# A change to a kernel

A Trainium2 kernel in raw Bass. Each change is traced through the code before it is run; then its result is given, and at the end why.

## The inputs

The reference program's inputs, by name, type and shape:

~~~text
L0_attn_x: float32 [16, 1024, 256]
L0_attn_Wq: float32 [256, 256]
L0_attn_bq: float32 [256]
L0_attn_Wk: float32 [256, 256]
L0_attn_Wv: float32 [256, 256]
L0_attn_bv: float32 [256]
L0_attn_Wo: float32 [256, 256]
L0_attn_bo: float32 [256]
L0_attn_lna_w: float32 [256]
L0_attn_lnc_w: float32 [16]
L0_attn_lnd_w: float32 [16]
L0_attn_Wlq: float32 [16, 16]
L0_attn_blq: float32 [16]
L0_attn_Wlk: float32 [16, 16]
L0_attn_blk: float32 [16]
L0_attn_Wlv: float32 [16, 16]
L0_attn_blv: float32 [16]
L0_attn_temp: float32 []
L0_attn_threshold: float32 []
L0_attn_factor: float32 []
L0_ffn_W: float32 [256, 256]
L0_ffn_b: float32 [256]
L0_ffn_lora_down: float32 [4, 100]
L0_ffn_lora_up: float32 [50, 4]
L0_ffn_down_aux: float32 [100, 256]
L0_ffn_up_aux: float32 [256, 50]
L1_attn_q_w: float32 [256, 256]
L1_attn_q_b: float32 [256]
L1_attn_kv_w: float32 [256, 512]
L1_attn_kv_b: float32 [512]
L1_attn_o_w: float32 [256, 256]
L1_attn_o_b: float32 [256]
L1_ffn_W_r: float32 [256, 256]
L1_ffn_W_k: float32 [256, 256]
L1_ffn_W_v: float32 [256, 256]
L1_ffn_mu_r: float32 [256]
L1_ffn_mu_k: float32 [256]
~~~

## The kernel

This version passes the check below. Parts that the changes do not touch are left out, as marked.

~~~python
import concourse.bass as bass
from concourse import mybir
from contextlib import ExitStack
FP32 = mybir.dt.float32
BF16 = mybir.dt.bfloat16
FP32R = mybir.dt.float32r
ALU = mybir.AluOpType
ACT = mybir.ActivationFunctionType
AX = mybir.AxisListType
P = 128
B, T, D = 16, 1024, 256
NH, HD = 16, 16
DC = D // P
E0 = 16
RT = B * E0 // P
BPT = P // E0
HPC = P // HD
MS = 512
TPM = MS // P
STEPS = B * T // MS
GH = 4
NG = NH // GH
QT = T // P
# ... lines 24 to 34 stand in the diff
    def __init__(self, eng, sem, base=0):
        self.eng, self.sem, self.base, self.n = eng, sem, base, 0
    def __call__(self, ins):
        self.n += 1
        ins.then_inc(self.sem, 1)
        self.eng.wait_ge(self.sem, self.base + self.n)
def prepare(nc, a, scr):
    ctx = ExitStack()
    with ctx:
        def sb(name, shape, dt=FP32):
            return ctx.enter_context(nc.sbuf_tensor(name, shape, dt))
        def sem(name):
            return ctx.enter_context(nc.semaphore(name))
        NC = B * DC
        W = NC * E0
        ROUNDS = 3
        ident = sb("p_ident", [P, P])
        ones = sb("p_ones", [P, P])
# ... lines 53 to 97 left out
        smax = sb("p_smax", [P, NC])
        ssum = sb("p_ssum", [P, NC])
# ... lines 100 to 105 stand in the diff
        b_raw, b_turned, b_dif, b_o = pair[1], pair[2], bank[5], bank[1]
        b_dev = b_mean
# ... lines 108 to 118 left out
        s_mean_pe, s_cen, s_sq, s_var_pe, s_ve, s_rstd, s_wide, s_dev_pe, s_nrm = (
            [sem(f"p_{w}_{n}") for n in "qk"]
# ... lines 121 to 125 left out
        s_raw_pe = sem("p_raw_pe")
        s_raw = [sem("p_raw_dve"), sem("p_raw_act")]
# ... lines 128 to 133 stand in the diff
        whole = lambda bk: bk[:, 0:RT * D].rearrange("p (r n) -> p r n", r=RT)
# ... lines 135 to 150 left out
        def _(sp):
            for b in range(B):
                at = b % BPT * E0
                if b % 2 == 0:
                    sp.dma_start(x[at:at + E0, b // BPT, :], a["x"][b, 0:E0, :]).then_inc(s_xin, 16)
            for dst, src in first_sp:
# ... lines 157 to 167 stand in the diff
            pool.memset(neghalf[:, :, :], -0.5).then_inc(s_const, 1)
# ... lines 169 to 182 left out
            for it in range(ROUNDS):
# ... lines 184 to 189 stand in the diff
            avgm = avg[:, :, :].rearrange("p h d -> p (h d)")
# ... lines 191 to 202 left out
            def variance(n, it):
                pe.wait_ge(s_sq[n], it + 1)
                for c in range(W // P):
                    mm = pe.matmul(b_var[n][:, c * HPC:(c + 1) * HPC], sq[n][:, c * P:(c + 1) * P], avgh[:, :],
                                   start=True, stop=True)
                mm.then_inc(s_var_pe[n], 1)
            def deviation(n, it):
                pe.wait_ge(s_wide[n], it + 1)
                for c in range(W // P):
                    mm = pe.transpose(b_dev[n][:, c * P:(c + 1) * P],
                                      wide[n][:, c, :, :].rearrange("p h d -> p (h d)"), ident[:, :])
                mm.then_inc(s_dev_pe[n], 1)
            def products(rows, spread):
                for c in range(NC):
                    at = 32 * (c % 4)
                    mm = pe.matmul(b_raw[at:at + 32, c // 4 * P:(c // 4 + 1) * P], rows[:, c * E0:c * E0 + 2 * E0],
                                   spread[:, c, :, :].rearrange("p h n -> p (h n)"), start=True, stop=True)
                return mm
            def turn_back(copied):
                for half in range(2):
                    pe.wait_ge(s_raw[half], copied)
                for c in range(NC // 4):
                    mm = pe.transpose(b_turned[:, c * P:(c + 1) * P], raw[:, c // 4, c % 4 * P:(c % 4 + 1) * P], ident[:, :])
# ... lines 226 to 228 left out
            for k in range(DC):
                for r in range(RT):
                    at = (k * RT + r) * P
                    mm = pe.transpose(b_x[:, at:at + P], xn[:, r, k * P:(k + 1) * P], ident[:, :])
# ... lines 233 to 236 left out
            for n in (1, 0, 2):
                for k in range(DC):
                    for c in range(DC):
                        mm = pe.matmul(b_lat[n][:, k * RT * P:(k + 1) * RT * P], wqkv[:, n, c, k * P:(k + 1) * P],
# ... lines 241 to 502 left out
def project(nc, a, scr):
    ctx = ExitStack()
    with ctx:
        def sb(name, shape, dt=FP32):
            return ctx.enter_context(nc.sbuf_tensor(name, shape, dt))
        def sem(name):
            return ctx.enter_context(nc.semaphore(name))
        ident = sb("j_ident", [P, P])
# ... lines 511 to 534 left out
        x1s = [sb(f"j_x1s{i}", [P, DC, MS], FP32R) for i in range(2)]
        mix = sb("j_mix", [P, 2, DC, MS])
# ... lines 537 to 543 stand in the diff
        ksq = [sb(f"j_ksq{i}", [P, DC, MS], FP32R) for i in range(2)]
# ... lines 545 to 547 left out
        bank = [ctx.enter_context(nc.psum_tensor(f"j_b{i}", [P, 2 * 512], FP32)) for i in range(4)]
        s_w = sem("j_weights")
        s_set = sem("j_set")
# ... lines 551 to 561 left out
        s_wh = sem("j_w_hi_done")
# ... lines 563 to 570 stand in the diff
        s_kv, s_ffn, s_xo, s_res = sem("j_kv_pe"), sem("j_ffn_ready"), sem("j_xo_ready"), sem("j_res_ready")
        s_q_out, s_k_out = sem("j_q_stored"), [sem(f"j_k_stored{i}") for i in range(2)]
# ... lines 573 to 575 left out
        s_xbias = sem("j_xbias")
# ... lines 577 to 583 stand in the diff
        every = lambda t, n=TPM: t.rearrange("p (o n) -> p o n", o=1).to_broadcast([P, n, D])
        block = ctx.enter_context(nc.Block())
        lo = [(ident[:, :], a["ident"])]
        stage = [full[:, i // DC, i % DC, :].rearrange("p (k n) -> p k n", k=DC) for i in range(4)]
        stage += [rest[:, i // DC, i % DC, :].rearrange("p (k n) -> p k n", k=DC) for i in range(3)]
        lo += [(stage[i], src.rearrange("(k p) n -> p k n", p=P)) for i, src in enumerate(
            (scr["w0"], a["q_w"], a["kv_w"][:, 0:D], a["kv_w"][:, D:2 * D], a["WrT"], a["WkkT"], a["WvvT"]))]
# ... lines 591 to 598 left out
        def _(sp):
            sp.dma_start(x[:, 0, :, :], xt[0]).then_inc(s_x[0], 16)
            for dst, src in lo[1::2]:
                sp.dma_start(dst, src).then_inc(s_w, 16)
            sp.dma_start(x[:, 1, :, :], xt[1]).then_inc(s_x[1], 16)
# ... lines 604 to 611 stand in the diff
                sp.dma_start(res_d[m], res[:, half, :, :]).then_inc(s_res_out[half], 16)
            def step(b, half, first, more):
# ... lines 614 to 624 left out
                store_parts(0, 0, b, half, m + 1, s_q_out)
            step(0, 0, True, True)
            step(0, 1, False, True)
            with sp.Fori(1, B - 1) as b:
                for half in range(2):
                    step(b, half, False, True)
# ... lines 631 to 639 stand in the diff
        def _(pe):
            def turn(bk, src):
                for k in range(DC):
                    for t in range(TPM):
                        at = k * MS + t * P
                        mm = pe.transpose(bk[:, at:at + P], src[:, t, k * P:(k + 1) * P], ident[:, :])
                return mm
            TERMS = [(k, x, y) for k in range(DC) for x, y in ((0, 0), (0, 1), (1, 0))]
            def by_token(bk, src, weight):
                for t in range(TPM):
                    for n, (k, x, y) in enumerate(TERMS):
                        mm = pe.matmul(bk[:, t * D:(t + 1) * D], src[x][:, k, t * P:(t + 1) * P], weight[y][:, k, :],
                                       start=(n == 0), stop=(n == len(TERMS) - 1))
                return mm
            def by_dim(bk, src, weight):
                for c in range(DC):
                    for n, (k, y, x) in enumerate(TERMS):
                        mm = pe.matmul(bk[:, c * MS:(c + 1) * MS], weight[y][:, k, c * P:(c + 1) * P], src[x][:, k, :],
# ... lines 658 to 697 left out
            pe.wait_ge(s_set, N_SET)
# ... lines 699 to 708 left out
            step(STEPS - 2, 0, False, True)
            step(STEPS - 1, 1, False, False)
            pe.wait_ge(s_ksl, STEPS)
            by_token(bank[3], ksq, w["wvv"]).then_inc(s_kv, 1)
        @block.scalar
# ... lines 714 to 722 stand in the diff
                    act.wait_ge(s_kk if i == 1 else s_r, m)
                nc.scalar.copy(mixs[0][:, i, :, :], mix[:, i, :, :]).then_inc(s_mixh[i], 1)
            def step(m, b, half, first, more):
                own, other = bank[2 + half], bank[3 - half]
                act.wait_ge(s_t2, m + 1)
                nc.scalar.copy(x1s[0][:, :, :], chunks(bank[0]))
                nc.scalar.copy(x1T[:, half, :, 1:MS + 1], chunks(bank[0])).then_inc(s_x1T, 1)
                if more:
                    act.wait_ge(s_t1, m + 2)
                    act.wait_ge(s_f0, m + 1)
                    nc.scalar.copy(xT[0][:, :, :], chunks(bank[1])).then_inc(s_xT, 1)
                act.wait_ge(s_x1T, m + 1)
                if half == 1:
                    nc.scalar.copy(x1T[:, 1, :, 0:1], x1T[:, 0, :, MS:MS + 1]).then_inc(s_xmu, 1)
                for i in (1, 0):
                    if not first:
                        act.wait_ge(s_mixl[i], m)
# ... lines 740 to 752 stand in the diff
                i.then_inc(s_full[0], 1)
# ... lines 754 to 773 stand in the diff
                    act.wait_ge(s_ksq, m)
# ... lines 775 to 783 left out
                nc.scalar.activation(gate[:, :, :], rows(other), ACT.Tanh, scale=0.5).then_inc(s_tanh, 1)
            for dst, src in lo[0::2]:
                act.dma_start(dst, src).then_inc(s_w, 16)
            act.wait_ge(s_w, n_w)
            flat4 = lambda t: t.rearrange("p a k n -> p (a k n)")
            nc.scalar.copy(flat4(w_hi[:, 0:4, :, :]), flat4(full[:, :, :, :])).then_inc(s_wh, 1)
            nc.scalar.copy(flat4(w_hi[:, 4:6, :, :]), flat4(rest[:, :, :, :])[:, 0:2 * DC * D]).then_inc(s_wh, 1)
            nc.scalar.activation(w_hi[:, 6, :, :].rearrange("p k n -> p (k n)"),
                                 flat4(rest[:, :, :, :])[:, 2 * DC * D:3 * DC * D], ACT.Copy, scale=0.5).then_inc(s_wh, 1)
            act.wait_ge(s_set, N_SET)
            act.wait_ge(s_t1, 1)
            nc.scalar.copy(xT[0][:, :, :], chunks(bank[1])).then_inc(s_xT, 1)
            step(0, 0, 0, True, True)
            step(1, 0, 1, False, True)
            with act.Fori(1, B - 1) as b:
                for half in range(2):
# ... lines 800 to 806 stand in the diff
            STEP_LINKS, PRO_LINKS = 4, 6
# ... lines 808 to 821 left out
            def layer0(m, half, link, first=False, meanwhile=None):
# ... lines 823 to 826 left out
                V.tensor_tensor(x1[:, half, :, :], rows(bank[2 + half]), x[:, half, :, :], ALU.add).then_inc(s_x1, 1)
# ... lines 828 to 853 left out
            def step(m, b, half, base, more, norm):
                static = isinstance(m, int)
                first = static and m == 0
# ... lines 857 to 904 left out
            V.scalar_tensor_tensor(w_lo[:, 6, :, :].rearrange("p k n -> p (k n)"),
                                   flat4(rest[:, :, :, :])[:, 2 * DC * D:3 * DC * D], 0.5,
                                   w_hi[:, 6, :, :].rearrange("p k n -> p (k n)").bitcast(FP32),
                                   ALU.mult, ALU.subtract).then_inc(s_set, 1)
            V.tensor_scalar(qbias[:, :], qbias[:, :], HD ** -0.5, None, ALU.mult).then_inc(s_set, 1)
            V.tensor_scalar(omu[:, :, :], mu[:, :, :], -1.0, 1.0, ALU.mult, ALU.add).then_inc(s_set, 1)
            V.tensor_tensor(bias0[:, 0, :], bias0[:, 0, :], bias0[:, 1, :], ALU.add).then_inc(s_set, 1)
            dve.wait_ge(s_set, N_SET)
            dve.wait_ge(s_xT, 1)
            V.tensor_tensor(xT[1][:, :, :], chunks(bank[1]), xT[0][:, :, :].bitcast(FP32),
                            ALU.subtract).then_inc(s_xTl, 1)
# ... lines 916 to 927 left out
        def _(pool):
            pool.memset(neghalf[:, :], -0.5).then_inc(s_neg, 1)
            pool.memset(v[:, :, :, :, HD:VW], 1.0).then_inc(s_set, 1)
            pool.memset(x1T[:, 0, :, 0:1], 0.0).then_inc(s_set, 1)
# ... lines 932 to 937 left out
            def with_bias(m, b, half):
                pool.wait_ge(s_xn, m + 1)
                if half == 0:
                    pool.tensor_tensor(x[:, half, :, :], x[:, half, :, :], every(bias0[:, 0, :]), ALU.add).then_inc(s_xbias, 1)
                    pool.wait_ge(s_xbias, b + 1)
                    pool.wait_ge(s_att, 16 * (b + 1))
# ... lines 944 to 975 stand in the diff
                if norm:
# ... lines 977 to 979 left out
            pool.wait_ge(s_set, N_SET)
# ... lines 981 to 986 left out
            with pool.Fori(1, B - 1) as b:
                for half in range(2):
# ... lines 989 to 995 stand in the diff
    key_side = [(j, 0, P * j, half - P * j) for j in range(QT // 2)]
    key_side += [(j, 1, max(half, P * j), T - max(half, P * j)) for j in range(QT)]
    return key_side
KEY_QUADS = quads()
NQ = len(KEY_QUADS)
def per_bank(n):
    return 512 // n if n in (128, 256) else 1
def max_units():
# ... lines 1004 to 1008 left out
    for i in range(QT):
        for k0 in range(0, (i + 1) * P, 512):
            w = min(512, (i + 1) * P - k0)
            units += (packed if w <= 256 else wide)(i, k0, w)
    return units
# ... lines 1014 to 1029 stand in the diff
    out = []
    for t in range(GROUPS):
        b, g = divmod(t, NG)
        for x, (r, h0) in enumerate(PIECES):
            out.append((t + at[x], "exp", t, x))
        for r in range(NQ):
# ... lines 1036 to 1059 left out
def attend(nc, a, scr, out):
    ctx = ExitStack()
    with ctx:
        def sb(name, shape, dt=FP32):
            return ctx.enter_context(nc.sbuf_tensor(name, shape, dt))
        def sem(name):
            return ctx.enter_context(nc.semaphore(name))
        ident = sb("t_ident", [P, P])
# ... lines 1068 to 1084 stand in the diff
        yT = sb("t_yT", [P, DC, T])
        res = sb("t_res", [P, QT, D])
        o = sb("t_o", [P, QT, D])
# ... lines 1088 to 1094 stand in the diff
        s_qk = [sem(f"t_qk_in{g}") for g in range(NG)]
        s_vin = [sem(f"t_v_in{g}") for g in range(NG)]
        s_a = sem("t_a_pe")
        s_au = sem("t_a_used")
# ... lines 1099 to 1105 left out
        s_mp = sem("t_split_step")
        s_mw = sem("t_mrows_written")
        s_m = [sem(f"t_m_in{g}") for g in range(NG)]
        s_res = sem("t_res_in")
        s_out = sem("t_out_stored")
        PLAN = plan()
        SLOT = [e for e in PLAN if e[0] in ("max", "rows", "norm", "turn", "out")]
        number = {e: n for n, e in enumerate(SLOT)}
        used = [sum(e[0] != "turn" for e in SLOT[:n + 1]) for n in range(len(SLOT))]
# ... lines 1115 to 1166 stand in the diff
                    load_k(sp, b + 1, g)
                    load_v(b + 1, g)
                if what == "residual":
                    if t > 0:
                        sp.wait_ge(s_au, used[number["out", t - 1, 1]])
                    sp.dma_start(res[:, :, :], resd[t]).then_inc(s_res, 16)
                if what == "store":
                    sp.wait_ge(s_au, used[number["out", t, 1]])
                    sp.dma_start(outd[t], o[:, :, :]).then_inc(s_out, 16)
            sp.wait_ge(s_out, 16 * B)
        @block.tensor
        def _(pe):
            def free_slot(n):
# ... lines 1180 to 1183 left out
                else:
                    pe.wait_ge(s_au, used[n - 2])
            def largest(t, u, n):
                i, k0, w, parts = MAX_UNITS[u]
                b, g = divmod(t, NG)
# ... lines 1189 to 1211 stand in the diff
                for x in range(4):
                    mm = pe.transpose(apair[n % 2][:, 0, x * P:(x + 1) * P], yu[:, c, x * P:(x + 1) * P], ident[:, :])
                mm.then_inc(s_a, 1)
            def by_channel(b, k, n):
                pe.wait_ge(s_au, used[number["norm", NG * b + NG - 1, 1]])
                free_slot(n)
                for t in range(QT):
                    mm = pe.transpose(apair[n % 2][:, t // 4, t % 4 * P:(t % 4 + 1) * P],
                                      y[:, b % 2, t, k * P:(k + 1) * P], ident[:, :])
                mm.then_inc(s_a, 1)
            def projected(b, half, n):
                pe.wait_ge(s_at, DC * (b + 1))
                free_slot(n)
                for x in range(4):
                    t = 4 * half + x
                    for k in range(DC):
                        mm = pe.matmul(apair[n % 2][:, x // 2, x % 2 * D:(x % 2 + 1) * D], yT[:, k, t * P:(t + 1) * P],
# ... lines 1229 to 1248 stand in the diff
                b, g = divmod(t, NG)
# ... lines 1250 to 1257 left out
                for h in range(GH):
                    mm = pe.matmul(ybank[32 * h:32 * h + 32, q0 - 512 * c:q0 - 512 * c + w],
                                   v[g][:, j, h * VW:h * VW + 32], prob[:, (NQ * t + r) % 3, h, 0:w],
                                   start=(j == 0), stop=(j == (QT // 2 if c == 0 else QT) - 1))
                mm.then_inc(s_pv, 1)
            pe.wait_ge(s_c0, 16 * 4)
            pe.wait_ge(s_set, 5)
# ... lines 1265 to 1278 left out
                    weigh(t, x)
# ... lines 1280 to 1292 stand in the diff
                act.wait_ge(s_pv, NQ * t + (4 if c == 0 else NQ))
                if t > 0:
                    act.wait_ge(s_a, number["norm", t - 1, c] + 1)
                nc.scalar.copy(yu[:, c, :], ybank[:, :]).then_inc(s_yu, 1)
            def turned_y(b, k):
                n = number["turn", b, k]
# ... lines 1299 to 1309 stand in the diff
                if what == "exp":
                    exponent(t, x)
                elif what == "copy":
# ... lines 1313 to 1316 left out
        def _(dve):
            V = nc.vector
            def largest(t, u, n):
                i, k0, w, parts = MAX_UNITS[u]
                z, bk = t % 2, apair[n % 2]
                if u == 0 and t > 1:
                    dve.wait_ge(s_mp, SPLITS * (t - 1))
                dve.wait_ge(s_a, n + 1)
                if i < QT // 2:
                    dst = mx[:, z, :, :, i]
# ... lines 1327 to 1336 stand in the diff
                                    mx2[:, z, 0, :, :, :].rearrange("p s x i -> p (s x) i"),
                                    mx2[:, z, 1, :, :, :].rearrange("p s x i -> p (s x) i"), ALU.min).then_inc(s_mx, 1)
            def lifted(t, n):
# ... lines 1340 to 1346 stand in the diff
                piece = apair[n % 2][:, 0, :].rearrange("p (t h n) -> p t h n", t=4, h=GH)
                V.reciprocal(rec[:, c, :, :], piece[:, :, :, HD]).then_inc(s_mx, 1)
                dve.wait_ge(s_mx, done["norm", t, c])
                V.tensor_tensor(
                    y[:, b % 2, 4 * c:4 * c + 4, g * GH * HD:(g + 1) * GH * HD].rearrange("p t (h d) -> p t h d", d=HD),
                    piece[:, :, :, 0:HD],
                    rec[:, c, :, :].rearrange("p t (h o) -> p t h o", o=1).to_broadcast([P, 4, GH, HD]),
                    ALU.mult).then_inc(s_au, 1)
            def summed(b, half, n):
                dve.wait_ge(s_a, n + 1)
                if half == 0:
                    dve.wait_ge(s_res, 16 * (b + 1))
                    if b > 0:
                        dve.wait_ge(s_out, 16 * b)
                V.tensor_tensor(o[:, 4 * half:4 * half + 4, :].rearrange("p t n -> p (t n)"),
                                apair[n % 2][:, :, :].rearrange("p x n -> p (x n)"),
                                res[:, 4 * half:4 * half + 4, :].rearrange("p t n -> p (t n)"), ALU.add).then_inc(s_au, 1)
            dve.wait_ge(s_set, 4)
            for g in range(NG):
                i = V.memset(v[g][:, :, GH * VW:VPAD], 0.0)
            i.then_inc(s_set, 1)
            for what, t, x in PLAN:
                if what == "max":
                    largest(t, x, number[what, t, x])
                elif what == "rows":
# ... lines 1372 to 1375 left out
                    summed(t, x, number[what, t, x])
# ... lines 1377 to 1391 stand in the diff
                pool.affine_select(piece, piece, [[0, GH], [1, P]], ALU.is_ge, zero, base=0,
# ... lines 1393 to 1409 stand in the diff
                elif what == "split":
                    split(t)
def kernel(**inputs):
# ... lines 1413 to 1418 left out
        array = np.ascontiguousarray(array)
# ... lines 1420 to 1428 left out
    for name, of in turned.items():
        give(name, np.asarray(inputs[of]).T)
    for name, of in plain.items():
# ... lines 1432 to 1453 left out
    k_pos = np.stack([t - t % 8, t % 8, np.full(T, 8)]).astype(bf16)
    slope = np.broadcast_to(head[:, None] / NH, (NH, T))
    q_pos = np.stack([slope, slope, -head[:, None] * (t // P)[None, :]]).astype(bf16)
# ... lines 1457 to 1460 left out
        return nc.dram_tensor(name, shape, dt, kind="Internal").ap()
    scr = {"w0": scratch("scr_w0", (D, D)), "attn0": scratch("scr_attn0", (B * E0, D)),
           "qs": scratch("scr_q", (3, B, D, T), BF16), "ks": scratch("scr_k", (3, B, D, T), BF16),
           "v": scratch("scr_v", (B, T, NH * VW)), "res": scratch("scr_res", (B, T, D)),
           "m": scratch("scr_m", (NG, 3 * GH * QT, P), BF16)}
# ... lines 1466 to 1471 left out
~~~

## The check

Each version is built for the chip and then run in the instruction-level simulator with its race detector on. The run must end, and the outputs must be finite and agree with the reference within bounds. A version can fail by a data race, a semaphore race, a deadlock, NaN or inf, wrong values, a read of memory that it has not written, or a refusal by the build. The simulator fills memory that was never written with NaN and refuses most reads of bytes that still belong to an earlier tile.

## Change 1, to the kernel above

~~~diff
--- before.py
+++ after.py
@@ -24,11 +24,6 @@
 VW = HD + 1
 VPAD = GH * VW + 32 - VW
 NPOS = 3
-NSLOT = 6
-KA = NPOS + NSLOT * HD
-KB = KA + 3
-Q_PART = [0, 0, 0, 1, 1, 2]
-K_PART = [0, 1, 2, 0, 1, 0]
 EPS = 1e-5
 BIG = -1e30
 class Chain:
@@ -100,6 +95,8 @@
         ai = [sb(f"p_ai{i}", [P, W]) for i in range(ROUNDS)]
         dif = sb("p_dif", [P, W])
         dsum = sb("p_dsum", [P, 8])
+        pos = [sb(f"p_pos{i}", [P, NPOS * n * T // P], BF16) for i, n in enumerate((NH, GH))]
+        posf = [sb(f"p_posf{i}", [P, NPOS * n * T // P]) for i, n in enumerate((NH, GH))]
         pair = [ctx.enter_context(nc.psum_tensor(f"p_b{i}", [P, 1024], FP32)) for i in range(4)]
         bank = [pair[i // 2][:, i % 2 * 512:(i % 2 + 1) * 512] for i in range(8)]
         b_lora, b_x, b_lat, b_mean, b_var = bank[0], bank[1], bank[2:5], bank[5:7], bank[0:2]
@@ -128,6 +125,10 @@
         s_dif, s_dif_pe, s_conv, s_sel = (sem(f"p_{n}") for n in ("dif_ready", "dif_pe", "conv", "sel"))
         s_o_pe, s_o, s_out = sem("p_o_pe"), sem("p_o"), sem("p_stored")
         s_link = sem("p_dve_link")
+        s_pos = sem("p_positions")
+        scr["qpos"] = nc.dram_tensor("scr_qpos", (NPOS, NH, T), FP32, kind="Internal").ap()
+        scr["kpos"] = nc.dram_tensor("scr_kpos", (NPOS, GH, T), FP32, kind="Internal").ap()
+        flat_pos = lambda t: t.rearrange("a h (o n) -> (a h o) n", n=8).rearrange("(p m) n -> p (m n)", p=P)
         groups = lambda t: t.rearrange("p (c n) -> p c n", n=E0)
         turned = b_turned[:, :].rearrange("p (c n) -> p c n", n=2 * E0)[:, :, 0:E0]
         col = lambda t: t.rearrange("p (h o) -> p h o", o=1)
@@ -157,11 +158,16 @@
                 sp.dma_start(dst, src).then_inc(s_in, 16)
             for dst, src in late:
                 sp.dma_start(dst, src).then_inc(s_late, 16)
+            for i, name in enumerate(("q_pos", "k_pos")):
+                sp.dma_start(pos[i][:, :], flat_pos(a[name])).then_inc(s_pos, 16)
+            for i, name in enumerate(("qpos", "kpos")):
+                sp.wait_ge(s_pos, 32 + i + 1)
+                sp.dma_start(flat_pos(scr[name]), posf[i][:, :]).then_inc(s_out, 16)
             sp.wait_ge(s_lora, 3)
             sp.dma_start(scr["w0"].rearrange("(k p) n -> p k n", p=P), wt[:, :, :]).then_inc(s_out, 16)
             sp.wait_ge(s_o, 1)
             sp.dma_start(scr["attn0"].rearrange("(r p) n -> p r n", p=P), xn[:, :, :]).then_inc(s_out, 16)
-            sp.wait_ge(s_out, 32)
+            sp.wait_ge(s_out, 64)
         @block.gpsimd
         def _(pool):
             pool.memset(ones[:, :], 1.0).then_inc(s_const, 1)
@@ -184,6 +190,9 @@
                 power(0, it)
                 if it + 1 < ROUNDS:
                     power(1, it + 1)
+            pool.wait_ge(s_pos, 32)
+            for i in range(2):
+                pool.tensor_copy(posf[i][:, :], pos[i][:, :]).then_inc(s_pos, 1)
         @block.tensor
         def _(pe):
             bdm = bd[:, :, :, :].rearrange("p n h d -> p n (h d)")
@@ -537,7 +546,7 @@
         mixs = [sb(f"j_mixs{i}", [P, 2, DC, MS], FP32R) for i in range(2)]
         full = sb("j_full", [P, 2, DC, MS])
         rest = sb("j_rest", [P, 2, DC, MS])
-        part = sb("j_part", [P, 3, 3, DC, MS], BF16)
+        part = sb("j_part", [P, 3, 2, DC, MS], FP32R)
         v = sb("j_v", [P, 2, TPM, NH, VW])
         kact = sb("j_kact", [P, DC, MS])
         kfull = sb("j_kfull", [P, DC, MS])
@@ -563,8 +572,7 @@
         s_neg = sem("j_neghalf_set")
         s_q, s_full = sem("j_q_pe"), [sem("j_q_full"), sem("j_k_full")]
         s_k = sem("j_k_pe")
-        s_hi, s_res1 = [sem("j_q_hi"), sem("j_k_hi")], [sem("j_q_res1"), sem("j_k_res1")]
-        s_mid, s_lo = [sem("j_q_mid"), sem("j_k_mid")], [sem("j_q_lo"), sem("j_k_lo")]
+        s_hi, s_lo = [sem("j_q_hi"), sem("j_k_hi")], [sem("j_q_lo"), sem("j_k_lo")]
         s_v, s_vb = sem("j_v_pe"), sem("j_v_ready")
         s_kk, s_relu, s_ksq = sem("j_kk_pe"), sem("j_relu"), sem("j_ksq")
         s_r, s_tanh = sem("j_r_pe"), sem("j_tanh")
@@ -577,7 +585,9 @@
         xt = a["x"].rearrange("b (h t p) c -> (b h) p t c", p=P, t=TPM)
         res_d = scr["res"].rearrange("b (h t p) c -> (b h) p t c", p=P, t=TPM)
         v_d = scr["v"].rearrange("b (h t p) c -> (b h) p t c", p=P, t=TPM)
-        part_d = [scr[n].rearrange("s b (k p) t -> b s p k t", p=P) for n in ("qs", "ks")]
+        for n in ("qf", "kf"):
+            scr[n] = nc.dram_tensor("scr_" + n, (2, B, D, T), FP32, kind="Internal").ap()
+        part_d = [scr[n].rearrange("s b (k p) t -> b s p k t", p=P) for n in ("qf", "kf")]
         att_d = scr["attn0"].rearrange("(b t) n -> b t n", t=E0)
         rows = lambda bk: bk[:, :].rearrange("p (t n) -> p t n", t=TPM)
         chunks = lambda bk: bk[:, :].rearrange("p (k n) -> p k n", k=DC)
@@ -604,8 +614,9 @@
             sp.dma_start(att[:, :], att_d[0]).then_inc(s_att, 16)
             def store_parts(n, slot, b, half, done, s_out):
                 sp.wait_ge(s_lo[n], done)
-                for s in range(3):
-                    sp.dma_start(part_d[n][b, s][:, :, half * MS:(half + 1) * MS], part[:, slot, s, :, :]).then_inc(s_out, 16)
+                for s in range(2):
+                    sp.dma_start(part_d[n][b, s][:, :, half * MS:(half + 1) * MS],
+                                 part[:, slot, s, :, :].bitcast(FP32)).then_inc(s_out, 16)
             def store_late(m, b, half):
                 store_parts(1, 1 + half, b, half, m + 1, s_k_out[half])
                 sp.wait_ge(s_res, m + 1)
@@ -631,9 +642,9 @@
             for half in range(2):
                 step(B - 1, half, False, False)
             store_late(STEPS - 1, B - 1, 1)
-            sp.wait_ge(s_q_out, 48 * STEPS)
+            sp.wait_ge(s_q_out, 32 * STEPS)
             for n in range(2):
-                sp.wait_ge(s_k_out[n], 48 * B)
+                sp.wait_ge(s_k_out[n], 32 * B)
                 sp.wait_ge(s_v_out[n], 16 * B)
                 sp.wait_ge(s_res_out[n], 16 * B)
         @block.tensor
@@ -714,9 +725,6 @@
         def _(act):
             def high_part(n, slot):
                 nc.scalar.copy(part[:, slot, 0, :, :], full[:, n, :, :]).then_inc(s_hi[n], 1)
-            def middle_part(n, slot, m):
-                act.wait_ge(s_res1[n], m + 1)
-                nc.scalar.copy(part[:, slot, 1, :, :], rest[:, n, :, :]).then_inc(s_mid[n], 1)
             def mix_high(i, m, first):
                 act.wait_ge(s_mix[i], m + 1)
                 if not first:
@@ -740,13 +748,10 @@
                     for k in range(DC):
                         nc.scalar.activation(mix[:, i, k, :], x1T[:, half, k, 1:MS + 1], ACT.Copy,
                                              scale=mu[:, i, k:k + 1]).then_inc(s_xmu, 1)
-                if not first:
-                    middle_part(1, 2 - half, m - 1)
                 mix_high(1, m, first)
                 act.wait_ge(s_q, m + 1)
                 if not first:
-                    act.wait_ge(s_res1[0], m)
-                    act.wait_ge(s_hi[0], m)
+                    act.wait_ge(s_lo[0], m)
                 for k in range(DC):
                     i = nc.scalar.activation(full[:, 0, k, :], own[:, k * MS:(k + 1) * MS], ACT.Identity,
                                              bias=qbias[:, k:k + 1], scale=HD ** -0.5)
@@ -754,20 +759,18 @@
                 mix_high(0, m, first)
                 act.wait_ge(s_full[0], m + 1)
                 if not first:
-                    act.wait_ge(s_q_out, 48 * m)
+                    act.wait_ge(s_q_out, 32 * m)
                 high_part(0, 0)
                 act.wait_ge(s_k, m + 1)
                 if not first:
-                    act.wait_ge(s_res1[1], m)
-                    act.wait_ge(s_hi[1], m)
+                    act.wait_ge(s_lo[1], m)
                 for k in range(DC):
                     i = nc.scalar.activation(full[:, 1, k, :], bank[0][:, k * MS:(k + 1) * MS], ACT.Identity,
                                              bias=kbias[:, k:k + 1])
                 i.then_inc(s_full[1], 1)
-                middle_part(0, 0, m)
                 act.wait_ge(s_full[1], m + 1)
                 if not (isinstance(b, int) and b == 0):
-                    act.wait_ge(s_k_out[half], 48 * b)
+                    act.wait_ge(s_k_out[half], 32 * b)
                 high_part(1, 1 + half)
                 act.wait_ge(s_kk, m + 1)
                 if not first:
@@ -800,7 +803,6 @@
                     step(2 * b + half, b, half, False, True)
             step(STEPS - 2, B - 1, 0, False, True)
             step(STEPS - 1, B - 1, 1, False, False)
-            middle_part(1, 2, STEPS - 1)
         @block.vector
         def _(dve):
             V = nc.vector
@@ -944,32 +946,23 @@
                     pool.tensor_tensor(x[0:E0, half, 0, :], x[0:E0, half, 0, :], att[:, :], ALU.add).then_inc(s_xb, 1)
                 else:
                     pool.tensor_tensor(x[:, half, :, :], x[:, half, :, :], every(bias0[:, 0, :]), ALU.add).then_inc(s_xb, 1)
-            def remainder(n, slot, m):
+            def low_part(n, slot, m):
                 pool.wait_ge(s_hi[n], m + 1)
-                pool.tensor_tensor(rest[:, n, :, :], full[:, n, :, :], part[:, slot, 0, :, :],
-                                   ALU.subtract).then_inc(s_res1[n], 1)
-            def low_part(n, slot, m):
-                pool.wait_ge(s_mid[n], m + 1)
-                pool.tensor_tensor(part[:, slot, 2, :, :], rest[:, n, :, :], part[:, slot, 1, :, :],
+                pool.tensor_tensor(part[:, slot, 1, :, :], full[:, n, :, :], part[:, slot, 0, :, :].bitcast(FP32),
                                    ALU.subtract).then_inc(s_lo[n], 1)
             def add_ffn(m, half):
                 pool.wait_ge(s_xo, m + 1)
                 pool.wait_ge(s_ffn, m + 1)
                 pool.tensor_tensor(res[:, half, :, :], res[:, half, :, :], ffn[:, :, :], ALU.add).then_inc(s_res, 1)
             def step(m, b, half, first, more, norm):
-                remainder(0, 0, m)
                 if more:
                     rs1(m + 1)
-                if not first:
-                    low_part(1, 2 - half, m - 1)
+                low_part(0, 0, m)
                 if not first:
                     add_ffn(m - 1, 1 - half)
                 if norm:
                     rs0(m + 2)
-                low_part(0, 0, m)
-                if not first:
-                    pool.wait_ge(s_lo[1], m)
-                remainder(1, 1 + half, m)
+                low_part(1, 1 + half, m)
                 if not (isinstance(b, int) and b == 0):
                     pool.wait_ge(s_res_out[half], 16 * b)
                 pool.tensor_tensor(res[:, half, :, :], x1[:, half, :, :], every(obias[:, :]), ALU.add).then_inc(s_xo, 1)
@@ -989,7 +982,6 @@
                     step(2 * b + half, b, half, False, True, True)
             step(STEPS - 2, B - 1, 0, False, True, False)
             step(STEPS - 1, B - 1, 1, False, False, False)
-            low_part(1, 2, STEPS - 1)
             add_ffn(STEPS - 1, 1)
 def quads():
     half = T // 2
@@ -1014,16 +1006,24 @@
 MAX_UNITS = max_units()
 NU = len(MAX_UNITS)
 GROUPS = NG * B
-PIECES = [(r, h0) for r in range(NQ) for h0 in range(0, GH, per_bank(KEY_QUADS[r][3]))]
+PIECES = []
+for _r, _q in enumerate(KEY_QUADS):
+    PIECES += [(_r, [h]) for h in range(GH)] if _q[3] > 256 else [(_r, [x, x + 2]) for x in range(2)]
 NP_ = len(PIECES)
 FIRST_PIECE = [min(x for x, p in enumerate(PIECES) if p[0] == r) for r in range(NQ)] + [NP_]
 DIAGONAL = [r for r, (j, c, q0, w) in enumerate(KEY_QUADS) if q0 == j * P]
 LEAD = 1.5
 SUB = 16
 NSUB = P // SUB - 1
+HALF = P // 2
+TERMS = ((0, 0), (0, 1), (1, 0))
+KD = len(TERMS) * HD
+KA = KD + NPOS
+KB = KA + 2
 KM = KB + NSUB
+LARGE = -2.0 ** 100
 def plan():
-    columns = [per_bank(KEY_QUADS[r][3]) * KEY_QUADS[r][3] for r, h0 in PIECES]
+    columns = [len(hs) * KEY_QUADS[r][3] for r, hs in PIECES]
     at = [sum(columns[:x]) / sum(columns) for x in range(NP_ + 1)]
     load = [len(u[3]) * u[2] + 130 for u in MAX_UNITS]
     when = [sum(load[:u]) / sum(load) for u in range(NU)]
@@ -1068,17 +1068,17 @@
         identb = sb("t_identb", [P, P], BF16)
         amask = sb("t_amask", [P, P], BF16)
         blocks = sb("t_blocks", [NSUB, P])
-        blockb = sb("t_blockb", [NSUB, P], BF16)
+        before = sb("t_before", [NSUB, P])
+        ones = sb("t_ones", [2, T])
         ow = sb("t_ow", [P, DC, D])
-        q_op = [sb(f"t_q{g}", [P, GH, T], BF16) for g in range(NG)]
-        k_op = [sb(f"t_k{g}", [P, GH, T], BF16) for g in range(NG)]
+        q_op = [sb(f"t_q{g}", [P, GH // 2, T], FP32R) for g in range(NG)]
+        k_op = [sb(f"t_k{g}", [P, GH // 2, T], FP32R) for g in range(NG)]
         v = [sb(f"t_v{g}", [P, QT, VPAD], FP32) for g in range(NG)]
         prob = sb("t_prob", [P, 3, GH, 512])
         mx = sb("t_mx", [P, 2, 2, 2, QT])
         mx2 = sb("t_mx2", [P, 2, 2, 2, 2, QT // 2])
-        mrest = sb("t_mrest", [P, 2, GH * QT])
-        mpart = sb("t_mpart", [P, 3, GH * QT], BF16)
-        mrows = sb("t_mrows", [3 * GH * QT, P], BF16)
+        mpart = sb("t_mpart", [P, 2, 2, 2 * QT], FP32R)
+        mrows = sb("t_mrows", [2 * GH * QT, P])
         yu = sb("t_yu", [P, 2, 512])
         rec = sb("t_rec", [P, 2, 4, GH])
         y = sb("t_y", [P, 2, QT, D])
@@ -1088,7 +1088,6 @@
         apair = [ctx.enter_context(nc.psum_tensor(f"t_a{i}", [P, 2, 512], FP32)) for i in range(2)]
         bbank = [ctx.enter_context(nc.psum_tensor(f"t_b{i}", [P, 512], FP32)) for i in range(3)]
         ybank = ctx.enter_context(nc.psum_tensor("t_y0", [P, 512], FP32))
-        abf = [t[:, 0, :].bitcast(BF16) for t in apair]
         s_c0 = sem("t_const_in")
         s_c = [sem(f"t_const_in{g}") for g in range(NG)]
         s_set = sem("t_set")
@@ -1115,52 +1114,54 @@
         turned = [sum(e[0] == "turn" for e in SLOT[:n + 1]) for n in range(len(SLOT))]
         small = [e for e in SLOT if e[0] == "norm" or (e[0] == "max" and e[2] == NU - 1)]
         done = {e: n + 1 for n, e in enumerate(small)}
-        LOADS = 2 * NSLOT
-        SPLITS = 4
-        qs = scr["qs"].rearrange("s b (h d) t -> s b d h t", d=HD)
-        ks = scr["ks"].rearrange("s b (h d) t -> s b d h t", d=HD)
+        LOADS = 4 * len(TERMS)
+        SPLITS = 2
+        qs = scr["qf"].rearrange("a b (g s x d) t -> a b g x d s t", g=NG, s=2, x=2)
+        ks = scr["kf"].rearrange("a b (g s x d) t -> a b g x d s t", g=NG, s=2, x=2)
+        qp = scr["qpos"].rearrange("a (g s x) t -> g x a s t", g=NG, x=2)
+        kp = scr["kpos"].rearrange("a (s x) t -> x a s t", x=2)
+        m_d = nc.dram_tensor("scr_m2", (NG, 2, 2 * 2 * QT, P), FP32, kind="Internal").ap()
+        rows = lambda t, x, lo, hi: t[HALF * x + lo:HALF * x + hi, :, :].bitcast(FP32)
         vs = scr["v"].rearrange("b (j p) (g c) -> b g p j c", p=P, g=NG)
         resd = scr["res"].rearrange("b (t p) c -> b p t c", p=P)
         outd = out.rearrange("b (t p) c -> b p t c", p=P)
         def load_q(eng, b, g):
-            for s in range(NSLOT):
-                at = NPOS + s * HD
-                eng.dma_start(q_op[g][at:at + HD, :, :],
-                              qs[Q_PART[s], b][:, g * GH:(g + 1) * GH, :]).then_inc(s_qk[g], 16)
+            for x in range(2):
+                for n, (part, _) in enumerate(TERMS):
+                    eng.dma_start(rows(q_op[g], x, HD * n, HD * n + HD), qs[part, b, g, x]).then_inc(s_qk[g], 16)
         def load_k(eng, b, g):
-            for s in range(NSLOT):
-                at = NPOS + s * HD
-                eng.dma_start(k_op[g][at:at + HD, :, :],
-                              ks[K_PART[s], b][:, g * GH:(g + 1) * GH, :]).then_inc(s_qk[g], 16)
+            for x in range(2):
+                for n, (_, part) in enumerate(TERMS):
+                    eng.dma_start(rows(k_op[g], x, HD * n, HD * n + HD), ks[part, b, g, x]).then_inc(s_qk[g], 16)
         def exps(t, r):
             return NP_ * t + FIRST_PIECE[r + 1]
-        tiles = lambda t: t.rearrange("p (o n) -> p o n", o=1).to_broadcast([NSUB, GH * QT, P])
+        tiles = lambda t: t.rearrange("p (o n) -> p o n", o=1).to_broadcast([NSUB, 2 * QT, P])
         block = ctx.enter_context(nc.Block())
         @block.sync
         def _(sp):
             def load_v(b, g):
                 sp.dma_start(v[g][:, :, 0:GH * VW], vs[b, g]).then_inc(s_vin[g], 16)
             for g in range(NG):
-                sp.dma_start(q_op[g][0:NPOS, :, :], a["q_pos"][:, g * GH:(g + 1) * GH, :]).then_inc(s_c[g], 16)
                 load_q(sp, 0, g)
                 if g == 0:
                     sp.dma_start(identb[:, :], a["identb"]).then_inc(s_c0, 16)
+                    sp.wait_ge(s_set, 4)
+                for x in range(2):
+                    sp.dma_start(rows(q_op[g], x, KB, KM).rearrange("p s (i n) -> p (s i) n", n=P),
+                                 tiles(before[:, :])).then_inc(s_c[g], 16)
+                for x in range(2):
+                    sp.dma_start(rows(q_op[g], x, KD, KA), qp[g, x]).then_inc(s_c[g], 16)
             for g in range(NG):
-                sp.dma_start(q_op[g][KB:KM, :, :].rearrange("p h (i n) -> p (h i) n", n=P),
-                             tiles(a["bmask"][SUB:P:SUB, :])).then_inc(s_c[g], 16)
                 load_v(0, g)
-            sp.wait_ge(s_set, 5)
-            for g in range(NG):
-                sp.dma_start(k_op[g][KB:KM, :, :].rearrange("p h (i n) -> p (h i) n", n=P),
-                             tiles(blockb[:, :])).then_inc(s_c[g], 16)
             for what, t, x in PLAN:
                 b, g = divmod(t, NG)
                 if what == "lift":
                     sp.wait_ge(s_au, used[number["rows", t, 0]])
-                    sp.dma_start(scr["m"][g], mrows[:, :]).then_inc(s_mw, 16)
+                    sp.dma_start(m_d[g].rearrange("x r q -> (x r) q"), mrows[:, :]).then_inc(s_mw, 16)
                     sp.wait_ge(s_mw, 16 * (t + 1))
-                    sp.dma_start(q_op[g][KA:KB, :, :].rearrange("p h t -> p (h t)"),
-                                 scr["m"][g].rearrange("(s n) q -> s (n q)", s=3)).then_inc(s_m[g], 16)
+                    for y in range(2):
+                        sp.dma_start(rows(q_op[g], y, KA, KB).rearrange("a s t -> a (s t)"),
+                                     m_d[g, y].rearrange("(a n) q -> a (n q)", a=2)).then_inc(s_m[g], 16)
                 if what == "load" and b + 1 < B:
                     sp.wait_ge(s_pv, NQ * (t + 1))
                     load_q(sp, b + 1, g)
@@ -1189,23 +1190,25 @@
                 bk = apair[n % 2]
                 if u == 0:
                     if b == 0:
-                        pe.wait_ge(s_c[g], 16 * 5)
+                        pe.wait_ge(s_c[g], 16 * 10)
                     pe.wait_ge(s_qk[g], 16 * LOADS * (b + 1))
                 free_slot(n)
                 diagonal = k0 + w == (i + 1) * P
-                for two in range(0, len(parts), 2):
-                    for h, x, at in parts[two:two + 2]:
-                        mm = pe.matmul(bk[:, x, at:at + w], q_op[g][0:KA, h, i * P:(i + 1) * P],
-                                       k_op[g][0:KA, h, k0:k0 + w], start=True, stop=not diagonal)
-                    if diagonal:
-                        for h, x, at in parts[two:two + 2]:
-                            mm = pe.matmul(bk[:, x, at + w - P:at + w], identb[:, :], amask[:, :], start=False, stop=True)
+                for h, x, at in parts:
+                    mm = pe.matmul(bk[:, x, at:at + w], q_op[g][HALF * x:HALF * x + KA, h // 2, i * P:(i + 1) * P],
+                                   k_op[g][HALF * x:HALF * x + KA, h // 2, k0:k0 + w],
+                                   start=h // 2 == parts[0][0] // 2, stop=not diagonal and h // 2 == parts[-1][0] // 2)
+                if diagonal:
+                    for h, x, at in parts:
+                        mm = pe.matmul(bk[:, x, at + w - P:at + w], identb[:, :], amask[:, :], start=False,
+                                       stop=h // 2 == parts[-1][0] // 2)
                 mm.then_inc(s_a, 1)
             def transposed_max(t, n):
                 pe.wait_ge(s_mp, SPLITS * (t + 1))
                 free_slot(n)
-                pe.transpose(abf[n % 2][0:3 * GH * QT, 0:P], mpart[:, :, :].rearrange("p s n -> p (s n)"),
-                             identb[:, :]).then_inc(s_a, 1)
+                pe.transpose(apair[n % 2][0:2 * GH * QT, 0, 0:P],
+                             mpart[:, :, :, :].rearrange("p x a n -> p (x a n)").bitcast(FP32),
+                             ident[:, :]).then_inc(s_a, 1)
             def by_query(t, c, n):
                 pe.wait_ge(s_yu, 2 * t + c + 1)
                 free_slot(n)
@@ -1229,20 +1232,22 @@
                                        ow[:, k, :], start=(k == 0), stop=(k == DC - 1))
                 mm.then_inc(s_a, 1)
             def logits(t, x):
-                r, h0 = PIECES[x]
+                r, heads = PIECES[x]
                 j, c, q0, w = KEY_QUADS[r]
                 b, g = divmod(t, NG)
                 p = NP_ * t + x
                 if x == 0:
-                    pe.wait_ge(s_m[g], 16 * (b + 1))
+                    pe.wait_ge(s_m[g], 32 * (b + 1))
                 if p >= 3:
                     pe.wait_ge(s_e, p - 2)
                 first = P if r in DIAGONAL else 0
-                for s in range(per_bank(w)):
-                    for n, lo, hi in ((KM, 0, first), (KB, first, w)):
+                for n, h in enumerate(heads):
+                    at = HALF * (h % 2)
+                    for deep, lo, hi in ((KM, 0, first), (KB, first, w)):
                         if lo < hi:
-                            mm = pe.matmul(bbank[p % 3][:, s * w + lo:s * w + hi], k_op[g][0:n, h0 + s, j * P:(j + 1) * P],
-                                           q_op[g][0:n, h0 + s, q0 + lo:q0 + hi], start=True, stop=True)
+                            mm = pe.matmul(bbank[p % 3][:, n * w + lo:n * w + hi],
+                                           k_op[g][at:at + deep, h // 2, j * P:(j + 1) * P],
+                                           q_op[g][at:at + deep, h // 2, q0 + lo:q0 + hi], start=True, stop=True)
                 mm.then_inc(s_b, 1)
             def weigh(t, r):
                 j, c, q0, w = KEY_QUADS[r]
@@ -1280,13 +1285,13 @@
         @block.scalar
         def _(act):
             def exponent(t, x):
-                r, h0 = PIECES[x]
-                w = KEY_QUADS[r][3]
-                p, q, m = NP_ * t + x, NQ * t + r, per_bank(w)
+                r, heads = PIECES[x]
+                w, m = KEY_QUADS[r][3], len(heads)
+                p, q = NP_ * t + x, NQ * t + r
                 if x == FIRST_PIECE[r] and q >= 3:
                     act.wait_ge(s_pv, q - 2)
                 act.wait_ge(s_b, p + 1)
-                nc.scalar.activation(prob[:, q % 3, h0:h0 + m, 0:w],
+                nc.scalar.activation(prob[:, q % 3, heads[0]:heads[-1] + 1:2, 0:w],
                                      bbank[p % 3][:, 0:m * w].rearrange("p (h n) -> p h n", h=m),
                                      ACT.Exp).then_inc(s_e, 1)
             def copy_y(t, c):
@@ -1299,11 +1304,16 @@
                 act.wait_ge(s_a, n + 1)
                 nc.scalar.copy(yT[:, k, :].rearrange("p (x n) -> p x n", x=2), apair[n % 2][:, :, :]).then_inc(s_at, 1)
             for g in range(NG):
-                act.dma_start(k_op[g][0:NPOS, :, :], a["k_pos"]).then_inc(s_c[g], 16)
                 load_k(act, 0, g)
                 if g == 0:
                     act.dma_start(amask[:, :], a["amask"]).then_inc(s_c0, 16)
-                act.dma_start(k_op[g][KA:KB, :, :], a["k_one"]).then_inc(s_c[g], 16)
+                    act.wait_ge(s_set, 4)
+                for x in range(2):
+                    act.dma_start(rows(k_op[g], x, KD, KA), kp[x]).then_inc(s_c[g], 16)
+                    act.dma_start(rows(k_op[g], x, KA, KB),
+                                  ones[:, :].rearrange("p (o n) -> p o n", o=1).to_broadcast([2, 2, T])).then_inc(s_c[g], 16)
+                    act.dma_start(rows(k_op[g], x, KB, KM).rearrange("p s (i n) -> p (s i) n", n=P),
+                                  tiles(blocks[:, :])).then_inc(s_c[g], 16)
             act.dma_start(ident[:, :], a["ident"]).then_inc(s_c0, 16)
             act.dma_start(ow[:, :, :], a["o_w"].rearrange("(k p) n -> p k n", p=P)).then_inc(s_c0, 16)
             for what, t, x in PLAN:
@@ -1327,10 +1337,10 @@
                 else:
                     dst = mx2[:, z, k0 // 512, :, :, i - QT // 2]
                 if len(parts) == GH:
-                    V.tensor_reduce(dst.rearrange("p s x -> p x s"), bk[:, :, 0:2 * w].rearrange("p x (s n) -> p x s n", s=2),
+                    V.tensor_reduce(dst, bk[:, :, 0:2 * w].rearrange("p x (s n) -> p x s n", s=2),
                                     AX.X, ALU.max, negate=True).then_inc(s_au, 1)
                 else:
-                    V.tensor_reduce(dst[:, parts[0][0] // 2, :], bk[:, :, 0:w], AX.X, ALU.max, negate=True).then_inc(s_au, 1)
+                    V.tensor_reduce(dst[:, :, parts[0][0] // 2], bk[:, :, 0:w], AX.X, ALU.max, negate=True).then_inc(s_au, 1)
                 if u == NU - 1:
                     dve.wait_ge(s_au, used[n])
                     V.tensor_tensor(mx[:, z, :, :, QT // 2:QT].rearrange("p s x i -> p (s x) i"),
@@ -1340,7 +1350,7 @@
                 dve.wait_ge(s_a, n + 1)
                 if t > 0:
                     dve.wait_ge(s_mw, 16 * t)
-                V.tensor_copy(mrows[:, :], abf[n % 2][0:3 * GH * QT, 0:P]).then_inc(s_au, 1)
+                V.tensor_copy(mrows[:, :], apair[n % 2][0:2 * GH * QT, 0, 0:P]).then_inc(s_au, 1)
             def normal(t, c, n):
                 b, g = divmod(t, NG)
                 dve.wait_ge(s_a, n + 1)
@@ -1377,15 +1387,17 @@
         @block.gpsimd
         def _(pool):
             zero = pool.to_reg(0.0)
-            pool.memset(blocks[:, :], 1.0).then_inc(s_set, 1)
+            pool.memset(blocks[:, :], 1.0)
+            pool.memset(before[:, :], LARGE)
+            pool.memset(ones[:, :], 1.0).then_inc(s_set, 1)
             pool.wait_ge(s_set, 1)
             pool.affine_select(blocks[:, :], blocks[:, :], [[1, P]], ALU.is_ge, zero, base=-SUB,
                                channel_multiplier=-SUB).then_inc(s_set, 1)
-            pool.wait_ge(s_set, 2)
+            pool.affine_select(before[:, :], before[:, :], [[-1, P]], ALU.is_ge, zero, base=SUB - 1,
+                               channel_multiplier=SUB).then_inc(s_set, 1)
+            pool.wait_ge(s_set, 3)
             pool.affine_select(blocks[:, :], blocks[:, :], [[-1, P]], ALU.is_ge, zero, base=2 * SUB - 1,
                                channel_multiplier=SUB).then_inc(s_set, 1)
-            pool.wait_ge(s_set, 3)
-            pool.tensor_copy(blockb[:, :], blocks[:, :]).then_inc(s_set, 1)
             def mask(t, r):
                 pool.wait_ge(s_e, exps(t, r))
                 piece = prob[:, (NQ * t + r) % 3, :, 0:P]
@@ -1393,17 +1405,13 @@
                                    channel_multiplier=-1).then_inc(s_mask, 1)
             def split(t):
                 n = SPLITS * t
-                flat = mx[:, t % 2, :, :, :].rearrange("p s x i -> p (s x i)")
+                flat = mx[:, t % 2, :, :, :].rearrange("p x s i -> p x (s i)")
                 pool.wait_ge(s_mx, done["max", t, NU - 1])
                 if t > 0:
                     pool.wait_ge(s_a, number["rows", t - 1, 0] + 1)
-                pool.tensor_copy(mpart[:, 0, :], flat).then_inc(s_mp, 1)
+                pool.tensor_copy(mpart[:, :, 0, :], flat).then_inc(s_mp, 1)
                 pool.wait_ge(s_mp, n + 1)
-                pool.tensor_tensor(mrest[:, 0, :], flat, mpart[:, 0, :], ALU.subtract).then_inc(s_mp, 1)
-                pool.wait_ge(s_mp, n + 2)
-                pool.tensor_copy(mpart[:, 1, :], mrest[:, 0, :]).then_inc(s_mp, 1)
-                pool.wait_ge(s_mp, n + 3)
-                pool.tensor_tensor(mpart[:, 2, :], mrest[:, 0, :], mpart[:, 1, :], ALU.subtract).then_inc(s_mp, 1)
+                pool.tensor_tensor(mpart[:, :, 1, :], flat, mpart[:, :, 0, :].bitcast(FP32), ALU.subtract).then_inc(s_mp, 1)
             for what, t, x in PLAN:
                 if what == "mask":
                     mask(t, x)
~~~

### Trace

1. The hunks, in order.
- Constants: NSLOT and the slot tables go; HALF=64, KD=48, KA=51, KB=53, KM=60 and LARGE arrive.
- `prepare`: `pos`, `posf`, `s_pos`, DRAM `scr_qpos` and `scr_kpos`; the final `s_out` wait is 64.
- `project`: `part` becomes [P,3,2,DC,MS] FP32R; the middle part and `rest` arithmetic go; store counts go from 48 to 32 a step.
- `PIECES`: pairs by head parity.
- `attend`: q/k operands become FP32R with two heads stacked at partitions 0 and 64; constants, loads, max, transpose, logits, exp, `s_set` and split all change.

2. `prepare`. Two DMAs take `s_pos` to 32. Pool waits for 32, then copies with +1 each. SP waits 33 and 34. Can other increments meet 33? Pool adds only after 32, and its two copies finish in queue order, so 33 means both loads and the first copy. The Trainium skill (DMA page) advises a dedicated semaphore and multiples of 16; the hazard it describes is partial counts from overlapping DMAs, and none remains in flight here. SP blocks on this before storing `w0` and `attn0`, while pool copies after all its rounds; in the printed lines only SP waits on `s_out`, and the loads are already issued, so no cycle shows. `s_out` receives qpos, kpos, w0, attn0: 64.

3. `flat_pos`: q has 3·16·128 = 6144 rows of 8, giving 48 rows a partition, 384 elements, equal to 3·16·1024/128. k gives 12·8 = 96. Both agree. The order is the same in and out, so DRAM keeps its layout.

4. `project`, who guards `part` and `full`? At m=0 ACT writes `full[0]`, then hi in slot 0, giving `s_hi[0]`=1; pool's `low_part(0,0,0)` writes index 1, giving `s_lo[0]`=1; SP stores two DMAs, 32. At m=1 ACT waits `s_lo[0]`≥1 before `full[0]`, and `s_lo` follows both readers of `full`. Hi waits `s_q_out`≥32, and pool's write follows hi, so both planes are guarded. K uses slot 1+half with `s_k_out[half]`≥32·b: at b=15, 480, and the end is 32·16 = 512. The removed `s_res1` waits lose nothing, since the `s_lo` waits now guard `full`, and `rest` has no printed reader or writer left in the steps.

5. Does pool's new order block? `rs1(m+1)` now precedes the wait for hi of m, so it waits for less than before. `low_part(1,...,m)` waits `s_hi[1]`, where `remainder(1)` waited for the same value. ACT's K part at m needs `s_lo[1]`≥m, from pool's step m-1. Nothing circular shows. `part` grows from 18432 to 24576 bytes; the rest of the total is partly left out.

6. Loads in `attend`. `LOADS`=12: three terms, two halves, q and k. `qs[part,b,g,x]` is [16,2,T] and fits `rows(q_op[g], x, 16n, 16n+16)`. q takes parts 0,0,1 and k takes 0,1,0, which are the three products. `s_c[g]`: SP gives 2 `before` and 2 `qp`; ACT gives 2·3; total 10, matching `16 * 10`. Rows 0–50 are loaded before `largest`, 53–59 as well, and 51–52 come from the lift for q and `ones` for k. No matmul reads row 60 or above.

7. `s_set`. Two pool memsets carry no increment; does the wait for 1 cover them? Each pool core runs its share in order, and the third memset signals when every core is done. Then 2 and 3 come from the two selects and 4 from the second `blocks` select; DVE gives 5. SP and ACT wait 4, so their DMAs read finished data.

8. Mask values. `before[p][j]` keeps LARGE where 15+16p-j≥0, queries before 16(p+1). `blocks[p]` is 1 for keys 16(p+1) to 16(p+1)+15. A key thus gets -2^100 only from queries before its subblock, which exp turns into 0. The remainder is handled by the affine mask on `prob`.

9. PSUM and row tiles. The Trainium skill warns that two row tiles may not write one bank at once. In `largest`, `HALF * x` pairs with `bk[:, x, ...]`: the row half is the bank index. In `logits`, `heads` is [h] or [x,x+2], one parity, so one row half per bank; reuse waits `s_e`≥p-2. The diagonal matmul takes all 128 rows, so it overlaps the row groups of either half and cannot run beside them.

10. Written bits. For packed heads 0..3, only h//2=0 starts in each bank; heads 2 and 3 find clear bits and overwrite their own columns. Then the `amask` matmuls add. A start on heads 2 or 3 would have cleared bits of heads 0 and 1, but it is absent. In `logits` every start is a complete result, so later clears harm nothing. The head-to-x map sits in left-out lines, but `parts[0][0] // 2` with both banks agrees with h=2s+x.

11. Max path. The reduction gives [x,s]; the split gives [P,2,16]; `mpart` flattens to 64 columns ordered x,a,s,i. The transpose is fp32 through `ident`, 64 rows in bank 0; `mrows` stores to `m_d[g]`; each half reads [2,2048] into [2,2·T]. `s_m` gets 32 a group, and `logits` waits 32(b+1). `s_mp` has two increments, matching `SPLITS`=2. Rewriting `mpart` waits for the former transpose, and `mrows` for `s_mw`.

12. Exp. `heads[0]:heads[-1] + 1:2` picks 0,2 or 1,3, or one head. Width at most 256 gives at most 512 columns. `NP_` becomes 40 from 38, used consistently in `s_e`, `exps` and `FIRST_PIECE`.

13. Legality and space. Row starts 0 and 64 with depths 51, 53, 60 fit a 64-row tile. DMAs go through FP32 bitcasts, so no cast is asked of SP or ACT. Whether the builder objects to FP32R operands filled by DMA, the Trainium skill does not say. q/k stay 8192 bytes per tensor; `ones` adds 4096.

14. Precision. Hi and lo reach the operands already split and written as FP32R; positions come from bf16; the max shift cancels in the quotient. The dropped lo·lo product is small.

15. Weighing: counts, shapes and guards agree. The riskiest new access is the two row halves writing max logits, closed by `bk[:, x, at:at + w]` with `HALF * x`. Residual doubt is on builder treatment of FP32R and left-out lines. The forecast is a pass.

Verdict before the run: it passes the check (chance of passing: 75 in 100).

### Result

The version passed the check. It also gave the right result on a Trainium2 chip.

## Why change 1 passed

A near version failed with a data race:

~~~text
PsumBankConflict: PSUM bank conflict (core 0): PE WRITE(t_a0) and the earlier PE WRITE(t_a0) both use PSUM bank 0, partitions 0-31, and nothing orders them: the earlier instruction is PE instruction #5067 and engine PE is only synchronized with PE instructions through #5064. PSUM collision: two Tensor Engine matmuls from different row tiles (stationary operands at SBUF partitions 0 and 64, tiling mode 64x128) write the same PSUM bank quadrant (partitions 0-127 and 0-127) without ordering. The PE array runs different row tiles of one tiling mode concurrently; on trn2 this is NRT error 1004 (PSUM_COLLISION) at 4 or more fp32 columns per matmul and silently wrong sums at 1-2 columns.
[cut]
~~~

From that version to this one:

~~~diff
--- before.py
+++ after.py
@@ -1195,14 +1195,12 @@
                 free_slot(n)
                 diagonal = k0 + w == (i + 1) * P
-                for two in range(0, len(parts), 2):
-                    for h, x, at in parts[two:two + 2]:
-                        mm = pe.matmul(bk[:, x, at:at + w], q_op[g][HALF * x:HALF * x + KA, h // 2, i * P:(i + 1) * P],
-                                       k_op[g][HALF * x:HALF * x + KA, h // 2, k0:k0 + w], start=True, stop=not diagonal)
-                    if diagonal:
-                        for swap in range(2):
-                            for h, x, at in parts[two:two + 2]:
-                                lo = HALF * (x ^ swap)
-                                mm = pe.matmul(bk[:, x, at + w - P:at + w], identb[lo:lo + HALF, :], amask[lo:lo + HALF, :],
-                                               start=False, stop=swap == 1)
+                for h, x, at in parts:
+                    mm = pe.matmul(bk[:, x, at:at + w], q_op[g][HALF * x:HALF * x + KA, h // 2, i * P:(i + 1) * P],
+                                   k_op[g][HALF * x:HALF * x + KA, h // 2, k0:k0 + w],
+                                   start=h // 2 == parts[0][0] // 2, stop=not diagonal and h // 2 == parts[-1][0] // 2)
+                if diagonal:
+                    for h, x, at in parts:
+                        mm = pe.matmul(bk[:, x, at + w - P:at + w], identb[:, :], amask[:, :], start=False,
+                                       stop=h // 2 == parts[-1][0] // 2)
                 mm.then_inc(s_a, 1)
             def transposed_max(t, n):
~~~

The place most likely to break is the one where two heads share a 128-partition operand. Matmuls on `HALF * x` rows use the row tile at partition 0 or 64. The Trainium skill (PSUM page) says two row tiles must not write one PSUM bank at the same time, and that it is left to software to order them. That rule decides the case.

In `largest`, `HALF * x` is paired with `bk[:, x, ...]`, so each row tile has its own bank. The diagonal mask is added by `identb[:, :]` and `amask[:, :]`, a matmul over all 128 rows and so not a half-row tile. In `logits`, `PIECES` groups heads of one parity, so each `bbank` piece is written from one half.

The near version split the mask into halves with `lo = HALF * (x ^ swap)`. With `swap` = 1, bank `x` was written from the other half. The message names two writes to `t_a0`, bank 0, from stationary partitions 0 and 64 in mode 64x128. It prints no source line; the pair is likely a row-0 matmul and the `x` = 0, `swap` = 1 matmul.

Start flags also hold: only the first head's matmul in each bank starts, so the later head's does not clear the bits that the mask additions need.

The trace in hindsight. The forecast was right. Step 9 decided it: it matched row half to bank in `largest`, parity to bank in `logits`, and took the diagonal matmul as full height. Its phrase that this matmul "cannot run beside" the halves is an inference; the clean run on the simulator and the right result on the chip agree with it. Step 10 correctly closed the written bits.

Recounted: 38 to 40 pieces, 10 constant loads per group, 64 `mpart` columns, 18432 to 24576 bytes in `part`.

The head-to-`x` map in step 10 and the space remainder in step 5 rested on left-out lines. The result settles the build doubt about FP32R operands in step 13 and the unmeasured precision claim in step 14.

To carry over. When heads are stacked at partitions 0 and 64 for half-height matmuls, check for every PSUM bank that all half-height writes come from one row half, including small accumulating matmuls such as a mask, unless something orders them.
